# Graph propagation, then an LSTM with a weight set chosen per step

A Trainium2 kernel in raw Bass, and a series of changes to it. Each change is traced through the code, then its result is given.

The kernel builds a dense 1280 × 1280 adjacency, runs ten propagation iterations over 10 row tiles held in `O0` and `O1`, and then projects the gate inputs of an LSTM for four weight sets into DRAM. The recurrent phase runs 1250 steps. In each step the vector engine chooses a set in `choose`, the tensor engine multiplies `hparts` by that set's `WH` into `gate_ps`, and `cell` together with the scalar engine produces the next state in `hparts`. Buffers of the recurrent phase, `gateT` the first of them, are allocated after the `project` stack has released `wst`, `wih` and `gstage`. Counting semaphores such as `h_ready`, `logits_mm`, `pick_ready` and `gates_mm` order the engines, and one count normally stands for one step.

## The inputs

The reference program's inputs, by name, type and shape:

~~~text
x: float32 [1250, 512]
src: int32 [21250]
dst: int32 [21250]
edge_weight: float32 [21250]
L0_gnn_alpha: float32 [1]
L0_gnn_beta: float32 [1]
L0_gnn_sigma: float32 [1]
L0_ffn_W_ih: float32 [4, 2048, 512]
L0_ffn_W_hh: float32 [4, 2048, 512]
L0_ffn_b_ih: float32 [4, 2048]
L0_ffn_b_hh: float32 [4, 2048]
L0_ffn_W_sel: float32 [4, 1536]
L0_ffn_b_sel: float32 [4]
~~~

## The kernel

This version passes the check below. Parts that the changes do not touch are left out, as marked.

~~~python
import concourse.bass as bass
from concourse import mybir
from contextlib import ExitStack
def gnn_then_selected_lstm(
    nc: bass.Bass,
    x: bass.AP,
    src_main: bass.AP,
    src_tail: bass.AP,
    dst_main: bass.AP,
    dst_tail: bass.AP,
    ew_main: bass.AP,
    ew_tail: bass.AP,
    scalars: bass.AP,
    w_ih: bass.AP,
    w_hh: bass.AP,
    b_ih: bass.AP,
    b_hh: bass.AP,
    w_sel_state: bass.AP,
    w_sel_x: bass.AP,
    out: bass.AP,
):
    f32, f16, i32, u32 = mybir.dt.float32, mybir.dt.float16, mybir.dt.int32, mybir.dt.uint32
    ALU, ACT, AX = mybir.AluOpType, mybir.ActivationFunctionType, mybir.AxisListType
    P = 128
    N, D = x.shape
    RT = -(-N // P)
    NP = RT * P
    LAST = N - (RT - 1) * P
    KC = D // P
    S = w_sel_x.shape[2]
    G = 4
    SUB = D // P
    EC = src_main.shape[1]
    ET = src_tail.shape[0]
    ECP = -(-(EC + 1) // 2) * 2
    NN = NP * NP
    CW = NN // P + 1
    ITERS = 10
    COLS = [(c, min(512, NP - c)) for c in range(0, NP, 512)]
    TB = 250
    TBN = N // TB
    TG = 25
    NBLK = N // TG
    EPS = 1e-5
    A, B = 11, 13
    GATE_SCALE = float(2 ** (A + B + 1))
    W_COLS = S * KC * 4 * D
    adj = [nc.dram_tensor(f"adjacency_{b}", (P * CW,), f32, kind="Internal").ap() for b in range(2)]
    gx_dram = nc.dram_tensor("gate_inputs", (S, P, N, G * SUB), f32, kind="Internal").ap()
    lx_dram = nc.dram_tensor("logit_inputs", (NP, S), f32, kind="Internal").ap()
    pick_dram = nc.dram_tensor("guessed_sets", (NP,), i32, kind="Internal").ap()
    x1_dram = nc.dram_tensor("x1_rows", (NP, D), f32, kind="Internal").ap()
    ctx = ExitStack()
    with ctx:
        def sb(name, shape, dt, where=ctx):
            return where.enter_context(nc.sbuf_tensor(name, shape, dt))
        def sem(name):
            return ctx.enter_context(nc.semaphore(name))
        ident = sb("ident", [P, P], f32)
        ones = sb("ones", [P, P], f32)
        xT = sb("xT", [P, KC, NP], f32)
        scal = sb("scal", [1, 3 + S], f32)
        scal_b = sb("scal_b", [P, 3 + S], f32)
# ... lines 64 to 66 left out
        rstd = sb("rstd", [P, RT], f32)
        square = sb("square", [P, RT], f32)
        root = sb("root", [P, RT], f32)
        newton = sb("newton", [P, RT], f32)
        ramp = sb("ramp", [P, S], f32)
        biases = sb("biases", [P, S * G * SUB], f32)
        bias2 = sb("bias2", [P, S * G * SUB], f32)
        wselx = sb("wselx", [P, KC, S], f32)
        wsel = sb("wsel", [P, S, 2 * SUB], f32)
        lx_t = sb("lx_t", [P, RT, S], f32)
# ... lines 77 to 79 left out
        with ExitStack() as graph:
            X = sb("X", [P, RT, D], f32, graph)
# ... lines 82 to 108 left out
        XB = Adj1[:, 0:RT * D].rearrange("p (t d) -> p t d", t=RT)
        WH = sb("WH", [P, S * KC, 2, 4, D], f16)
        with ExitStack() as project:
            wst = sb("wst", [P, 2, 2, D], f32, project)
            wih = sb("wih", [P, G, KC, D], f32, project)
            gstage = sb("gstage", [P, TB, G * SUB], f32, project)
        gateT = sb("gateT", [P, G * SUB, 33], f32)
# ... lines 116 to 120 left out
        hfull = sb("hfull", [P, SUB], f32)
        hparts = sb("hparts", [P, SUB, 17], f16)
        lprod = sb("lprod", [P, S, 2 * SUB + 1], f32)
        lpart = sb("lpart", [P, S], f32)
        lmax = sb("lmax", [1, 1], f32)
        lmark = sb("lmark", [1, S], f32)
        pick = sb("pick", [1, 1], i32)
        hist = xT
        gblk = sb("gblk", [P, 2, S, TG, G * SUB], f32)
        lx_row = sb("lx_row", [1, NP, S], f32)
        pick_row = sb("pick_row", [1, NP], i32)
        x1_t = sb("x1_t", [P, 2, D], f32)
        out_t = sb("out_t", [P, 2, D], f32)
        ps = ctx.enter_context(nc.psum_tensor("ps", [P, 8, 512], f32))
        gate_ps = ps[:, 0, :]
        logit_ps = ps[0:1, 1, 0:S]
        x_in = sem("x_in")
        square_ready = sem("square_ready")
        root_ready = sem("root_ready")
        edges_in = sem("edges_in")
        adj_zeroed = sem("adj_zeroed")
        places_free = [sem(f"places_free{b}") for b in range(2)]
        small_in = sem("small_in")
        zero_set = sem("zero_set")
        consts = sem("consts")
        masks = sem("masks")
        v = sem("v")
        a = sem("a")
        scal_mm = sem("scal_mm")
        ab_ready = sem("ab_ready")
        xn_ready = sem("xn_ready")
        trans_mm = sem("trans_mm")
# ... lines 153 to 172 left out
        o_part = sem("o_part")
        o_ready = sem("o_ready")
        x1_ready = sem("x1_ready")
        x1_out = sem("x1_out")
# ... lines 177 to 220 left out
        EIT = ECP // 2
        NCH = len(COLS)
        TQ = [(q, min(4, RT - q)) for q in range(0, RT, 4)]
        NTQ = KC * len(TQ)
        block = ctx.enter_context(nc.Block())
        @block.sync
        def _(sp):
# ... lines 228 to 241 left out
            sp.dma_start(lx_dram.rearrange("(t p) s -> p t s", p=P), lx_t[:, :, :]).then_inc(lx_out, 16)
            sp.dma_start(pick_dram.rearrange("(t p) -> p t", p=P), pick_t[:, :], allow_slow_non_contiguous=True).then_inc(lx_out, 16)
            sp.wait_ge(x1_out, 16)
            sp.wait_ge(graph_free, 1)
            for g in range(G):
                sp.dma_start(wih[:, g, :, :].rearrange("p k n -> p (k n)"), w_ih[:, 0, g, :]).then_inc(wih_in[g], 16)
            def store(s, tb):
                sp.wait_ge(proj_out, sp.snap((s * TBN + tb + 1) * (G * SUB) + 8))
                sp.dma_start(gx_dram[bass.ds(s, 1), :, bass.ds(tb * TB, TB), :].rearrange("a p t c -> p (a t c)"),
                             gstage[:, :, :].rearrange("p t c -> p (t c)")).then_inc(gx_stored, 16)
            with sp.Fori(0, S - 1) as s:
                with sp.Fori(0, TBN - 1) as tb:
                    store(s, tb)
                for g in range(G):
                    sp.wait_ge(proj_mm, sp.snap((s * TBN + TBN - 1) * (G * SUB) + (g + 1) * SUB))
                    sp.dma_start(wih[:, g, :, :].rearrange("p k n -> p (k n)"),
                                 w_ih[:, bass.ds(s + 1, 1), g, :].rearrange("p a n -> p (a n)")).then_inc(wih_in[g], 16)
                store(s, TBN - 1)
            with sp.Fori(0, TBN) as tb:
                store(S - 1, tb)
            sp.wait_ge(gx_stored, 16 * (S * TBN + 1))
            sp.wait_ge(lx_out, 32)
            for b in range(2):
                sp.wait_ge(whh_low[b], S * KC + 1)
            sp.dma_start(lx_row[0:1, :, :], lx_dram.rearrange("(a t) s -> a t s", a=1)).then_inc(rows_in, 16)
            sp.dma_start(pick_row[0:1, :], pick_dram.rearrange("(a t) -> a t", a=1)).then_inc(rows_in, 16)
            def load_block(t0, b):
                sp.dma_start(gblk[:, b, :, :, :].rearrange("p s t c -> p s (t c)"),
                             gx_dram[:, :, bass.ds(t0, TG), :].rearrange("s p t c -> p s (t c)")).then_inc(gblk_in[b], 16)
            for b in range(2):
                load_block(b * TG, b)
            with sp.Fori(1, NBLK // 2) as i:
                n = sp.snap(i)
                for b in range(2):
                    sp.wait_ge(gblk_used[b], n)
                    load_block(i * (2 * TG) + b * TG, b)
            for t in range(RT):
                b = t % 2
                if t >= 2:
# ... lines 281 to 285 left out
        def _(pool):
            pool.wait_ge(consts, 1)
            pool.affine_select(out=below[:, :], in_=ones[:, :], compare_op=ALU.is_gt, fill=0.0, base=0,
                               pattern=[[-1, P]], channel_multiplier=1).then_inc(masks, 1)
            pool.affine_select(out=not_ident[:, :], in_=ones[:, :], compare_op=ALU.not_equal, fill=0.0, base=0,
                               pattern=[[-1, P]], channel_multiplier=1).then_inc(masks, 1)
            pool.wait_ge(consts, 2)
            pool.affine_select(out=ident[:, :], in_=ident[:, :], compare_op=ALU.not_equal, fill=1.0, base=0,
                               pattern=[[-1, P]], channel_multiplier=1).then_inc(masks, 1)
            pool.iota(dump_i[:, :], pattern=[[0, 1]], base=NN, channel_multiplier=1).then_inc(masks, 1)
            last_word = pool.alloc_register("last_word")
            pool.reg_mov(last_word, P * CW - 1)
            pool.wait_ge(adj_zeroed, 32)
            for b in range(2):
                pool.sem_inc(places_free[b], 1)
            with pool.Fori(0, EIT) as i:
                n = pool.snap(i + 1)
                n16 = pool.snap(i * 16 + 16)
                for b in range(2):
                    pool.wait_ge(places_ready[b], n)
                    pool.wait_ge(edge_out[b], n)
                    pool.sem_inc(scatter_seen, 1)
                    pool.indirect_dma_start(
                        out=adj[b].rearrange("(n a) -> n a", a=1),
                        out_offset=bass.IndirectOffsetOnAxis(ap=where_[:, b, :], axis=0),
                        in_=total[:, b, :], in_offset=None, compute_op=ALU.add,
                        bounds_check=last_word, oob_is_err=True).then_inc(scattered[b], 16)
                for b in range(2):
                    pool.wait_ge(scattered[b], n16)
# ... lines 315 to 317 left out
            with pool.Fori(0, S * KC) as i:
                n = pool.snap(i + 1)
                for b in range(2):
                    pool.wait_ge(whh_high[b], n)
                    pool.tensor_tensor(WH[:, bass.ds(i, 1), 1, 2 * b:2 * b + 2, :].rearrange("p a j n -> p (a j n)"),
                                       wst[:, b, :, :].rearrange("p j n -> p (j n)"),
                                       WH[:, bass.ds(i, 1), 0, 2 * b:2 * b + 2, :].rearrange("p a j n -> p (a j n)"),
                                       ALU.subtract).then_inc(whh_low[b], 1)
            pool.wait_ge(rows_in, 32)
            pool.wait_ge(lx_ready, 2)
            pool.tensor_copy(lprod[0:1, :, 2 * SUB], lx_row[0:1, 0, :]).then_inc(lx0_set, 1)
            with pool.Fori(0, N) as t:
                n = pool.snap(t + 1)
                pool.wait_ge(lpart_ready, n)
                pool.tensor_copy(lprod[0:1, :, 2 * SUB:2 * SUB + 1].rearrange("a s c -> a (s c)"),
                                 lx_row[0:1, bass.ds(t + 1, 1), :].rearrange("a t s -> a (t s)")).then_inc(lx_next, 1)
                pool.wait_ge(h_full, n)
                pool.tensor_copy(hist[:, :, bass.ds(t, 1)].rearrange("p s t -> p (s t)"), hfull[:, :]).then_inc(hist_free, 1)
        @block.scalar
        def _(act):
            chain = [0]
            def link(ins):
                chain[0] += 1
                ins.then_inc(a, 1)
                act.wait_ge(a, chain[0])
# ... lines 343 to 354 left out
            def take_root(n):
                act.wait_ge(square_ready, n)
                act.activation(root[:, :], square[:, :], ACT.Sqrt).then_inc(root_ready, 1)
            take_root(1)
            take_root(2)
            def evacuate_transposes(first):
                for k in range(KC):
                    for q, (r0, m) in enumerate(TQ):
                        i = first + k * len(TQ) + q
                        act.wait_ge(trans_mm, i + 1)
                        act.activation(xT[:, k, r0 * P:(r0 + m) * P], ps[:, i % 8, 0:m * P], ACT.Copy).then_inc(trans_out, 1)
            evacuate_transposes(0)
            act.wait_ge(ab_ready, 3)
            for r in range(RT):
                for c, (c0, m) in enumerate(COLS):
# ... lines 370 to 372 left out
                    if r >= 2:
                        act.wait_ge(adj_ready, r - 1)
                    act.activation(sim[:, r % 2, c0:c0 + m], ps[:, 2 + 3 * (r % 2) + c, 0:m], ACT.Exp,
                                   scale=ab[:, 3:4]).then_inc(sim_exp, 1)
            take_root(3)
            evacuate_transposes(NTQ)
            act.wait_ge(x1_out, 16)
            act.wait_ge(graph_free, 1)
            w_v = w_hh.rearrange("p (c b n) -> p c b n", c=S * KC, b=2)
            with act.Fori(0, S * KC) as i:
                n = act.snap(i + 1)
                n2 = act.snap(i * 2 + 2)
                n16 = act.snap(i * 16 + 16)
                for b in range(2):
                    act.wait_ge(whh_low[b], n)
                    act.dma_start(wst[:, b, :, :].rearrange("p j n -> p (j n)"),
                                  w_v[:, bass.ds(i, 1), b, :].rearrange("p a n -> p (a n)")).then_inc(whh_in[b], 16)
                for b in range(2):
                    act.wait_ge(whh_in[b], n16)
                    act.activation(wst[:, b, :, 0:3 * P], wst[:, b, :, 0:3 * P], ACT.Copy, scale=float(2 ** (A - 1))).then_inc(whh_scaled[b], 1)
                    act.activation(wst[:, b, :, 3 * P:D], wst[:, b, :, 3 * P:D], ACT.Copy, scale=float(2 ** A)).then_inc(whh_scaled[b], 1)
                for b in range(2):
                    act.wait_ge(whh_scaled[b], n2)
                    act.activation(WH[:, bass.ds(i, 1), 0, 2 * b:2 * b + 2, :].rearrange("p a j n -> p (a j n)"),
                                   wst[:, b, :, :].rearrange("p j n -> p (j n)"), ACT.Copy).then_inc(whh_high[b], 1)
            with act.Fori(0, NBLK // 2) as i:
                nb = act.snap(i * 16 + 16)
                for b in range(2):
                    act.wait_ge(gblk_in[b], nb)
                    with act.Fori(0, TG) as tl:
                        n = act.snap(i * (2 * TG) + tl + (b * TG + 1))
                        act.wait_ge(pick_ready, n)
                        act.sem_inc(pick_seen, 1)
                        r = act.value_load(pick[0:1, 0:1], min_val=1, max_val=S)
                        act.activation(gateT[:, :, 32:33].rearrange("p c a -> p (c a)"),
                                       gblk[:, b, bass.ds(r - 1, 1), bass.ds(tl, 1), :].rearrange("p s t c -> p (s t c)"),
                                       ACT.Copy).then_inc(gx_set, 1)
                        act.wait_ge(gates_ready, n)
                        act.activation(acts[:, 0:G * SUB], gates[:, :], ACT.Tanh, scale=1.0 / GATE_SCALE).then_inc(acts_ready, 1)
                        act.wait_ge(c_ready, n)
                        act.activation(tanc[:, :], acts[:, G * SUB:G * SUB + SUB], ACT.Tanh, scale=0.5).then_inc(tanc_ready, 1)
                    act.sem_inc(gblk_used[b], 1)
            for t in range(RT):
                b = t % 2
# ... lines 417 to 420 left out
        def _(dve):
            chain = [0]
            def link(ins):
                chain[0] += 1
                ins.then_inc(v, 1)
                dve.wait_ge(v, chain[0])
            dve.memset(X[:, RT - 1, :], 0.0).then_inc(zero_set, 1)
            dve.memset(Adj1[:, :], 0.0).then_inc(zero_set, 1)
            dve.memset(ones[:, :], 1.0).then_inc(consts, 1)
            dve.memset(ident[:, :], 0.0).then_inc(consts, 1)
            dve.memset(src_i[:, :], 0)
# ... lines 432 to 435 left out
            dve.wait_ge(scal_mm, 1)
            dve.tensor_copy(scal_b[:, :], ps[:, 7, 0:3 + S]).then_inc(scal_mm, 1)
            dve.wait_ge(ab_ready, 2)
            dve.tensor_scalar(ab[:, 3:4], ab[:, 2:3], 0.25, None, ALU.mult).then_inc(ab_ready, 1)
            roots = [0]
            def inverse_root(to):
                roots[0] += 1
                dve.sem_inc(square_ready, 1)
                dve.wait_ge(root_ready, roots[0])
                link(dve.reciprocal(to[:, :], root[:, :]))
                link(dve.tensor_tensor(newton[:, :], to[:, :], to[:, :], ALU.mult))
                link(dve.tensor_tensor(newton[:, :], newton[:, :], square[:, :], ALU.mult))
                link(dve.tensor_scalar(newton[:, :], newton[:, :], -0.5, 1.5, ALU.mult, ALU.add))
                link(dve.tensor_tensor(to[:, :], to[:, :], newton[:, :], ALU.mult))
            def layernorm_stats():
                for r in range(RT):
                    dve.bn_stats(stats[:, r, :], X[:, r, :]).then_inc(v, 1)
                    chain[0] += 1
                dve.wait_ge(v, chain[0])
                for r in range(RT):
                    dve.bn_aggr(mv[:, r, :], stats[:, r, :]).then_inc(v, 1)
                    chain[0] += 1
                dve.wait_ge(v, chain[0])
                link(dve.tensor_scalar(square[:, :], mv[:, :, 1], EPS, None, ALU.add))
                inverse_root(rstd)
# ... lines 461 to 482 left out
            with dve.Fori(0, EIT) as i:
# ... lines 484 to 488 left out
                for b in range(2):
                    dve.wait_ge(kr_ready[b], n)
                    dve.tensor_scalar(same[:, b, :], ps[:, 2 * b, 0:P], kcol[b], None, ALU.is_equal).then_inc(same_ready[b], 1)
                    dve.scalar_tensor_tensor(out=junk[:, b, :], in0=ps[:, 2 * b, 0:P], scalar=kcol[b], in1=below[:, :],
                                             op0=ALU.is_equal, op1=ALU.mult, accum_out=earlier[:, b:b + 1]).then_inc(earlier_ready[b], 1)
# ... lines 494 to 497 left out
                for b in range(2):
# ... lines 499 to 501 left out
                    dve.wait_ge(total_mm[b], n)
                    dve.tensor_copy(total[:, b, :], ps[:, 2 * b + 1, 0:1]).then_inc(edge_out[b], 1)
            dve.wait_ge(adj_in, 32)
            for r in range(RT):
                dve.tensor_tensor(Adj[:, r, :], Adj[:, r, :], Adj1[:, r * NP:(r + 1) * NP], ALU.add).then_inc(adj_sum, 1)
            for r in range(RT):
                c = r // 4
                q = r * P - COLS[c][0]
                dve.wait_ge(sim_mm, NCH * r + c + 1)
                blk = ps[:, 2 + 3 * (r % 2) + c, q:q + P]
                dve.tensor_tensor(blk, blk, not_ident[:, :], ALU.mult).then_inc(sim_masked, 1)
                dve.wait_ge(adj_sum, r + 1)
                dve.wait_ge(sim_exp, NCH * (r + 1))
                dve.tensor_tensor(Adj[:, r, :], Adj[:, r, :], sim[:, r % 2, :], ALU.mult).then_inc(adj_ready, 1)
            dve.wait_ge(deg_mm, 1)
            link(dve.tensor_scalar(den[:, :], ps[:, 0, 0:RT], ab[:, 0:1], ab[:, 1:2], ALU.mult, ALU.add))
            link(dve.tensor_scalar(den[:, :], den[:, :], ab[:, 0:1], None, ALU.add))
            link(dve.reciprocal(den[:, :], den[:, :]))
            link(dve.tensor_scalar(adn[:, :], den[:, :], ab[:, 0:1], None, ALU.mult))
            link(dve.tensor_scalar(bdn[:, :], den[:, :], ab[:, 1:2], None, ALU.mult))
            for r in range(RT):
                link(dve.tensor_scalar(XB[:, r, :], O0[:, r, :], bdn[:, r:r + 1], None, ALU.mult))
            dve.sem_inc(prop_ready, 1)
            with dve.Fori(0, ITERS // 2) as i:
                for half, (old, new) in enumerate(((O0, O1), (O1, O0))):
                    for r in range(RT):
                        dve.scalar_tensor_tensor(out=new[:, r, :], in0=old[:, r, :], scalar=adn[:, r:r + 1], in1=XB[:, r, :],
                                                 op0=ALU.mult, op1=ALU.add).then_inc(o_part, 1)
                    for r in range(RT):
                        n = dve.snap(i * (2 * RT) + (half * RT + r + 1))
                        dve.wait_ge(o_part, n)
                        dve.wait_ge(prop_mm, n)
                        dve.scalar_tensor_tensor(out=new[:, r, :], in0=ps[:, r % 8, :], scalar=adn[:, r:r + 1], in1=new[:, r, :],
                                                 op0=ALU.mult, op1=ALU.add).then_inc(o_ready, 1)
                    dve.wait_ge(o_ready, n)
            dve.wait_ge(o_ready, ITERS * RT)
            for r in range(RT):
                link(dve.tensor_tensor(X[:, r, :], X[:, r, :], O0[:, r, :], ALU.add))
            dve.sem_inc(x1_ready, 1)
            layernorm_stats()
            for r in range(RT):
                dve.tensor_scalar(O1[:, r, :], X[:, r, :], mv[:, r, 0:1], rstd[:, r:r + 1], ALU.subtract, ALU.mult).then_inc(y_ready, 1)
            dve.wait_ge(small_in, 16 * 5)
            dve.wait_ge(lx_mm, 1)
            bsel = scal_b[:, 3:3 + S].rearrange("p (a s) -> p a s", a=1).broadcast_to([P, RT, S])
            link(dve.tensor_tensor(lx_t[:, :, :], ps[:, 0, 0:RT * S].rearrange("p (t s) -> p t s", s=S), bsel, ALU.add))
            link(dve.memset(lx_t[0:1, 0, :], 0.0))
            link(dve.memset(lx_t[0:1, 0, 0:1], 1.0))
            link(dve.tensor_reduce(lx_m[:, :], lx_t[:, :, :], AX.X, ALU.max))
            link(dve.tensor_tensor(lx_w[:, :, :], lx_t[:, :, :], lx_m[:, :].rearrange("p (t a) -> p t a", a=1).broadcast_to([P, RT, S]), ALU.is_ge))
# ... lines 552 to 557 left out
            link(dve.tensor_scalar(wsel[:, :, 0:SUB], wsel[:, :, 0:SUB], 0.5, None, ALU.mult))
            link(dve.tensor_scalar(wsel[:, :, SUB:2 * SUB], wsel[:, :, SUB:2 * SUB], float(2.0 ** -(B + 1)), None, ALU.mult))
            dve.wait_ge(graph_free, 1)
            dve.wait_ge(x1_out, 16)
            dve.sem_inc(proj_out, 8)
            dve.sem_inc(gx_stored, 16)
            with dve.Fori(0, S) as s:
                with dve.Fori(0, TBN) as tb:
                    stored = dve.snap((s * TBN + tb) * 16 + 16)
                    for c in range(G * SUB):
                        if c == 0:
                            dve.wait_ge(gx_stored, stored)
                        dve.wait_ge(proj_mm, dve.snap((s * TBN + tb) * (G * SUB) + (c + 1)))
                        dve.tensor_scalar(gstage[:, :, c], ps[:, c % 8, 0:TB], GATE_SCALE if c // SUB == 3 else GATE_SCALE / 2,
                                          biases[:, bass.ds(s * (G * SUB) + c, 1)], ALU.mult, ALU.add).then_inc(proj_out, 1)
            for b in range(2):
                dve.wait_ge(whh_low[b], S * KC + 1)
            dve.wait_ge(gx_stored, 16 * (S * TBN + 1))
            dve.wait_ge(proj_mm, S * TBN * G * SUB)
            dve.wait_ge(proj_out, S * TBN * G * SUB + 8)
            link(dve.memset(gateT[:, :, :], 0.0))
            link(dve.memset(gate_ps, 0.0))
            link(dve.memset(acts[:, G * SUB:G * SUB + SUB], 0.0))
            link(dve.memset(lprod[:, :, :], 0.0))
            dve.sem_inc(lx_ready, 1)
            dve.memset(hparts[:, :, :], 0.0).then_inc(h_ready, 1)
            dve.sem_inc(hist_free, 1)
            dve.wait_ge(lx0_set, 1)
            dve.tensor_reduce(lpart[:, :], lprod[:, :, :], AX.X, ALU.add).then_inc(lpart_ready, 1)
            def choose(n):
                dve.wait_ge(logits_mm, n)
                dve.tensor_reduce(lmax[:, :], logit_ps, AX.X, ALU.max).then_inc(lmax_ready, 1)
                dve.wait_ge(lmax_ready, n)
                dve.scalar_tensor_tensor(out=lmark[:, :], in0=logit_ps, scalar=lmax[:, 0:1], in1=ramp[0:1, :],
                                         op0=ALU.is_ge, op1=ALU.mult).then_inc(lmark_ready, 1)
                dve.wait_ge(lmark_ready, n)
                dve.tensor_reduce(pick[:, :], lmark[:, :], AX.X, ALU.max).then_inc(pick_ready, 1)
            def cell(n):
                dve.wait_ge(gates_mm, n)
                dve.transpose(gateT[:, :, 0:32], gate_ps.rearrange("p (c q) -> p c q", q=32)).then_inc(turned, 1)
                dve.wait_ge(turned, n)
                dve.wait_ge(gx_set, n)
# ... lines 600 to 611 left out
                dve.wait_ge(tanc_ready, n)
                dve.tensor_tensor(hparts[:, :, 0], osig[:, :], tanc[:, :], ALU.mult).then_inc(h_high, 1)
                dve.wait_ge(hist_free, n)
                dve.tensor_tensor(hfull[:, :], osig[:, :], tanc[:, :], ALU.mult).then_inc(h_full, 1)
                dve.wait_ge(h_high, n)
                dve.wait_ge(h_full, n)
                dve.tensor_tensor(hparts[:, :, 16], hfull[:, :], hparts[:, :, 0], ALU.subtract).then_inc(h_ready, 1)
            def logit_parts(n):
                dve.tensor_tensor(lprod[:, :, SUB:2 * SUB], hfull[:, :].rearrange("p (a c) -> p a c", a=1).broadcast_to([P, S, SUB]),
                                  wsel[:, :, SUB:2 * SUB], ALU.mult).then_inc(lprod_h, 1)
                dve.wait_ge(lprod_c, n)
                dve.wait_ge(lprod_h, n)
                dve.wait_ge(lx_next, n)
                dve.tensor_reduce(lpart[:, :], lprod[:, :, :], AX.X, ALU.add).then_inc(lpart_ready, 1)
            choose(1)
            with dve.Fori(0, N - 1) as t:
# ... lines 628 to 648 left out
        def _(pe):
            pe.wait_ge(consts, 1)
            pe.wait_ge(small_in, 16 * 5)
            nc.tensor.matmul(ps[:, 7, 0:3 + S], ones[0:1, :], scal[0:1, :], start=True, stop=True).then_inc(scal_mm, 1)
            pe.wait_ge(masks, 4)
            pe.wait_ge(scal_mm, 2)
            def transposes(src, first, ready, want):
                for k in range(KC):
                    for q, (r0, m) in enumerate(TQ):
                        i = first + k * len(TQ) + q
                        if i >= 8:
                            pe.wait_ge(trans_out, i - 7)
                        for r in range(r0, r0 + m):
                            if k == 0:
                                pe.wait_ge(ready, r + 1)
                            last = nc.tensor.transpose(ps[:, i % 8, (r - r0) * P:(r - r0 + 1) * P],
                                                       src[:, r, k * P:(k + 1) * P], ident[:, :])
                        last.then_inc(trans_mm, 1)
            transposes(O1, 0, xn_ready, 0)
            pe.wait_ge(trans_out, NTQ)
            with pe.Fori(0, EIT) as i:
                n = pe.snap(i + 1)
                for b in range(2):
                    pe.wait_ge(kd_ready[b], n)
                    nc.tensor.matmul(ps[:, 2 * b, 0:P], ones[:, :], kdiag[:, b, :], start=True, stop=True).then_inc(kr_ready[b], 1)
                for b in range(2):
                    pe.wait_ge(same_ready[b], n)
                    nc.tensor.matmul(ps[:, 2 * b + 1, 0:1], same[:, b, :], ew[:, bass.ds(i * 2 + b, 1)],
                                     start=True, stop=True).then_inc(total_mm[b], 1)
            pe.wait_ge(edge_out[0], EIT)
            pe.wait_ge(edge_out[1], EIT)
            for r in range(RT):
                for c, (c0, m) in enumerate(COLS):
                    if r >= 2:
                        pe.wait_ge(sim_exp, NCH * (r - 2) + c + 1)
                    for k in range(KC):
                        last = nc.tensor.matmul(ps[:, 2 + 3 * (r % 2) + c, 0:m], xT[:, k, r * P:(r + 1) * P],
                                                xT[:, k, c0:c0 + m], start=(k == 0), stop=(k == KC - 1))
                    last.then_inc(sim_mm, 1)
            pe.wait_ge(adj_ready, RT)
            for r in range(RT):
                for c in range(RT):
                    last = nc.tensor.matmul(ps[:, 0, r:r + 1], Adj[:, c, r * P:(r + 1) * P], ones[:, 0:1],
                                            start=(c == 0), stop=(c == RT - 1))
            last.then_inc(deg_mm, 1)
            pe.wait_ge(prop_ready, 1)
            with pe.Fori(0, ITERS // 2) as i:
                for half, old in enumerate((O0, O1)):
                    if half == 1:
                        pe.wait_ge(o_ready, pe.snap(i * (2 * RT) + RT))
                    for r in range(RT):
                        if r >= 8:
                            pe.wait_ge(o_ready, pe.snap(i * (2 * RT) + (half * RT + r - 7)))
                        for c in range(RT):
                            last = nc.tensor.matmul(ps[:, r % 8, :], Adj[:, c, r * P:(r + 1) * P], old[:, c, :],
                                                    start=(c == 0), stop=(c == RT - 1))
                        last.then_inc(prop_mm, 1)
                pe.wait_ge(o_ready, pe.snap(i * (2 * RT) + 2 * RT))
            transposes(O1, NTQ, y_ready, 0)
            pe.wait_ge(trans_out, 2 * NTQ)
            pe.sem_inc(graph_free, 1)
            for t in range(RT):
                for k in range(KC):
                    last = nc.tensor.matmul(ps[:, 0, t * S:(t + 1) * S], xT[:, k, t * P:(t + 1) * P], wselx[:, k, :],
                                            start=(k == 0), stop=(k == KC - 1))
            last.then_inc(lx_mm, 1)
            pe.wait_ge(lx_ready, 1)
            with pe.Fori(0, S) as s:
                n16 = pe.snap(s * 16 + 16)
                with pe.Fori(0, TBN) as tb:
                    for g in range(G):
                        pe.wait_ge(wih_in[g], n16)
                        for u in range(SUB):
                            c = g * SUB + u
                            done = pe.snap((s * TBN + tb) * (G * SUB) + (c + 1))
                            pe.wait_ge(proj_out, done)
                            for k in range(KC):
                                last = nc.tensor.matmul(ps[:, c % 8, 0:TB], wih[:, g, k, u * P:(u + 1) * P],
                                                        xT[:, k, bass.ds(tb * TB, TB)], start=(k == 0), stop=(k == KC - 1))
                            last.then_inc(proj_mm, 1)
            for b in range(2):
                pe.wait_ge(whh_low[b], S * KC + 1)
            def products(s, n):
                for k in range(KC):
                    for part in range(2):
                        for j in range(4):
                            last = nc.tensor.matmul(gate_ps[32 * j:32 * j + 17, :], hparts[:, k, :], WH[:, s * KC + k, part, j, :],
                                                    start=(k == 0 and part == 0), stop=(k == KC - 1 and part == 1),
                                                    tile_position=(0, 32 * j))
                last.then_inc(gates_mm, 1)
            r = pe.alloc_register("chosen")
            with pe.Fori(0, N) as t:
                n = pe.snap(t + 1)
                pe.wait_ge(lpart_ready, n)
                nc.tensor.matmul(logit_ps, ones[:, 0:1], lpart[:, :], start=True, stop=True).then_inc(logits_mm, 1)
                pe.wait_ge(h_ready, n)
                pe.wait_ge(pick_ready, n)
                pe.sem_inc(pick_seen, 1)
                pe.reg_load(r, pick[0:1, 0:1])
                with pe.If_lt(r, 3):
                    with pe.If_lt(r, 2):
                        products(3, n)
                    with pe.Else():
                        products(2, n)
                with pe.Else():
                    with pe.If_lt(r, 4):
                        products(1, n)
                    with pe.Else():
                        products(0, n)
            pe.wait_ge(hist_free, N + 1)
            for t in range(RT):
                rows = P if t < RT - 1 else LAST
                if t >= 2:
                    pe.wait_ge(out_sum, SUB * (t - 1))
                for s in range(SUB):
                    last = nc.tensor.transpose(ps[0:rows, 2 + t % 2, s * P:(s + 1) * P], hist[:, s, t * P:t * P + rows], ident[:, :])
                last.then_inc(out_mm, 1)
def kernel(**inputs):
    import numpy as np
    import concourse.bacc as bacc
    from concourse import mybir as mb
    from concourse.bass_utils import run_bass_kernel_spmd
    get = {k: np.asarray(val) for k, val in inputs.items()}
    P, D, S = 128, get["x"].shape[1], get["L0_ffn_W_ih"].shape[0]
    edges = get["src"].shape[0]
    main = edges // P * P
    order = [0, 1, 3, 2]
    def cut(a):
        return a[:main].reshape(P, main // P), a[main:].reshape(edges - main, 1)
    def by_unit(a):
        a = a.reshape(S, 4, 4, 4, 32)[::-1, order]
        return a.transpose(2, 4, 0, 1, 3).reshape(P, S * 16)
# ... lines 781 to 803 left out
    for name, a in arrays.items():
        a = np.ascontiguousarray(a)
        given[f"in_{name}"] = a
        args.append(nc.dram_tensor(f"in_{name}", a.shape, mb.dt.from_np(a.dtype), kind="ExternalInput").ap())
    out = nc.dram_tensor("out_rows", get["x"].shape, mb.dt.from_np(get["x"].dtype), kind="ExternalOutput").ap()
# ... lines 809 to 812 left out
~~~

## The check

Each version is built for the chip and then run in the instruction-level simulator with its race detector on. The run must end, and the outputs must be finite and agree with the reference within bounds. A version can fail by a data race (a PSUM bank conflict among them), a semaphore race, a deadlock, NaN or inf, wrong values, a read of memory that it has not written, or a refusal by the build. The simulator fills memory that was never written with NaN and refuses most reads of bytes that still belong to an earlier tile.

## Change 1, to the kernel above

~~~diff
--- before.py
+++ after.py
@@ -42,6 +42,7 @@
     TG = 25
     NBLK = N // TG
     EPS = 1e-5
+    WARM = 7
     A, B = 11, 13
     GATE_SCALE = float(2 ** (A + B + 1))
     W_COLS = S * KC * 4 * D
@@ -134,6 +135,7 @@
         ps = ctx.enter_context(nc.psum_tensor("ps", [P, 8, 512], f32))
         gate_ps = ps[:, 0, :]
         logit_ps = ps[0:1, 1, 0:S]
+        seal_ps = ps[0:1, 2, 0:1]
         x_in = sem("x_in")
         square_ready = sem("square_ready")
         root_ready = sem("root_ready")
@@ -395,6 +397,7 @@
                     act.wait_ge(whh_scaled[b], n2)
                     act.activation(WH[:, bass.ds(i, 1), 0, 2 * b:2 * b + 2, :].rearrange("p a j n -> p (a j n)"),
                                    wst[:, b, :, :].rearrange("p j n -> p (j n)"), ACT.Copy).then_inc(whh_high[b], 1)
+            act.activation(root[:, :], square[:, :], ACT.Tanh)
             with act.Fori(0, NBLK // 2) as i:
                 nb = act.snap(i * 16 + 16)
                 for b in range(2):
@@ -729,32 +732,50 @@
             for b in range(2):
                 pe.wait_ge(whh_low[b], S * KC + 1)
             def products(s, n):
+                pe.wait_ge(h_ready, n)
                 for k in range(KC):
                     for part in range(2):
+                        if k == 1 and part == 0:
+                            pe.wait_ge(lpart_ready, n)
+                            nc.tensor.matmul(logit_ps, ones[:, 0:1], lpart[:, :], start=True, stop=True).then_inc(logits_mm, 1)
                         for j in range(4):
-                            last = nc.tensor.matmul(gate_ps[32 * j:32 * j + 17, :], hparts[:, k, :], WH[:, s * KC + k, part, j, :],
+                            nc.tensor.matmul(gate_ps[32 * j:32 * j + 17, :], hparts[:, k, :], WH[:, s * KC + k, part, j, :],
                                                     start=(k == 0 and part == 0), stop=(k == KC - 1 and part == 1),
                                                     tile_position=(0, 32 * j))
-                last.then_inc(gates_mm, 1)
-            r = pe.alloc_register("chosen")
-            with pe.Fori(0, N) as t:
-                n = pe.snap(t + 1)
-                pe.wait_ge(lpart_ready, n)
-                nc.tensor.matmul(logit_ps, ones[:, 0:1], lpart[:, :], start=True, stop=True).then_inc(logits_mm, 1)
-                pe.wait_ge(h_ready, n)
-                pe.wait_ge(pick_ready, n)
-                pe.sem_inc(pick_seen, 1)
-                pe.reg_load(r, pick[0:1, 0:1])
-                with pe.If_lt(r, 3):
-                    with pe.If_lt(r, 2):
+            passes = pe.alloc_register("passes")
+            step = pe.alloc_register("step")
+            guess = pe.alloc_register("guess")
+            chosen = pe.alloc_register("chosen")
+            pe.reg_mov(passes, N)
+            pe.reg_mov(step, 1)
+            pe.wait_ge(rows_in, 32)
+            pe.sem_inc(pick_seen, 1)
+            pe.reg_load(guess, pick_row[0:1, 0:1])
+            with pe.Fori(0, passes):
+                n = pe.snap(step, min_val=1, max_val=N)
+                with pe.If_lt(guess, 3):
+                    with pe.If_lt(guess, 2):
                         products(3, n)
                     with pe.Else():
                         products(2, n)
                 with pe.Else():
-                    with pe.If_lt(r, 4):
+                    with pe.If_lt(guess, 4):
                         products(1, n)
                     with pe.Else():
                         products(0, n)
+                pe.wait_ge(pick_ready, n)
+                pe.sem_inc(pick_seen, 1)
+                pe.reg_load(chosen, pick[0:1, 0:1])
+                with pe.If_eq(chosen, guess):
+                    nc.tensor.matmul(seal_ps, hparts[:, 0, 0:1], hparts[:, 0, 0:1], start=True, stop=True).then_inc(gates_mm, 1)
+                    for _ in range(WARM):
+                        nc.tensor.matmul(ps[0:17, 2, :], hparts[:, 0, :], WH[:, 0, 0, 0, :], start=True, stop=True)
+                    pe.reg_load(guess, pick_row[0:1, bass.ds(n, 1)])
+                    pe.reg_add(step, step, 1)
+                with pe.Else():
+                    pe.sem_inc(logits_mm, -1)
+                    pe.reg_mov(guess, chosen)
+                    pe.reg_add(passes, passes, 1)
             pe.wait_ge(hist_free, N + 1)
             for t in range(RT):
                 rows = P if t < RT - 1 else LAST
~~~

The recurrent loop now runs its gate products on a guessed set, repeats them when `pick` differs, and follows each accepted step with seven extra matmuls that take `hparts` as an operand. Two things are to be checked: whether every read of `hparts` by those matmuls precedes the vector engine's next write to it, and whether `gates_mm` rises only once the accepted products in `gate_ps` are complete.

The seven matmuls of `for _ in range(WARM):` take `hparts[:, 0, :]` as an operand and carry no `.then_inc`. The last count posted before them is the seal's `.then_inc(gates_mm, 1)`, and that count lets `cell` pass `dve.wait_ge(gates_mm, n)`. From there the vector and scalar engines proceed through `gates_ready`, `c_ready` and `tanc_ready`, none of which the tensor engine raises.

`cell` then writes `hparts[:, :, 0]`, and afterwards `hparts[:, :, 16]`. Both columns lie inside the 17 that the seven matmuls read in group 0. The write to column 0 is issued first, so it is the first access with no order against those reads; column 16 is a second one. Elapsed time alone stands between them, and the detector does not take that for an order.

`gates_mm` itself is sound. A rejected pass posts nothing to it, and the seal follows the 32 gate matmuls of the accepted pass. The Trainium skill's page "TensorE: Matmul & The Clock Gate" states that matmuls complete in program order, so `gate_ps` is complete at the count. The run fails on `hparts`.

Verdict: it fails with a data race.

Result: the version failed with a data race.

~~~text
RaceCondition: Single-core race (core 0)
WRITE(hparts) without proper synchronization with prior op READ(hparts) which is PE instruction #2998, but this WRITE is only synchronized with PE instructions through #2991.
Prior Instruction I-2536 :  PE Matmult out=[dt.float32@ps_set+1024:[[4096, 17], [1, 512]]] in=[dt.float16@WH_set:[[65536, 128], [1, 512]], dt.float16@hparts_set:[[68, 128], [1, 17]]] start_tensor_calc=True stop_tensor_calc=True tile_size=(128, 32) tile_position=(0, 0) 
Current Instruction I-1414 : DVE TensorTensor wait:S[tanc_ready]>=R[DVE_tmp_1398] out=[dt.float16@hparts_set:[[68, 128], [17, 4]]] in=[dt.float32@osig_set:[[4, 128], [1, 4]], dt.float32@tanc_set:[[4, 128], [1, 4]]] op=AluOpType.mult  update:S[h_high]++1
~~~

## Change 2, to the kernel above

~~~diff
--- before.py
+++ after.py
@@ -533,7 +533,7 @@
                         dve.wait_ge(prop_mm, n)
                         dve.scalar_tensor_tensor(out=new[:, r, :], in0=ps[:, r % 8, :], scalar=adn[:, r:r + 1], in1=new[:, r, :],
                                                  op0=ALU.mult, op1=ALU.add).then_inc(o_ready, 1)
-                    dve.wait_ge(o_ready, n)
+                dve.wait_ge(o_ready, n)
             dve.wait_ge(o_ready, ITERS * RT)
             for r in range(RT):
                 link(dve.tensor_tensor(X[:, r, :], X[:, r, :], O0[:, r, :], ALU.add))
~~~

The vector engine's wait on `o_ready` at the end of each propagation half moves out one level, so it runs once per pair of halves. Two things are to be checked: whether the second half's writes to `O0` come after the tensor engine's first-half reads of it, and whether the vector engine's first-half writes to `O1` are complete before its second half reads them.

In the first half `old` is `O0`, and the tensor engine posts `prop_mm` once per row tile after ten matmuls. The vector engine's last wait of that half, at r = 9, is `dve.wait_ge(prop_mm, n)` with n = 20i + 10, so all 100 matmuls have read `O0` before the second half writes it. That place holds.

The second half opens with ten `scalar_tensor_tensor` instructions that read `old[:, r, :]`, now `O1`, with no wait between them. `O1`'s final values carry `o_ready`, which the vector engine now awaits only after both halves. One indirect path remains: the tensor engine at r = 9 waited for `o_ready` of 20i + 2, so `prop_mm` of 20i + 10 proves tiles 0 and 1 complete. Tile 2 is proved by nothing, and its read races with its write.

The Trainium skill's page "VectorE: DVE Perf Modes" reports stale reads between consecutive instructions, removed by one intervening instruction. Nine intervene here, so by that measurement a chip would read correct data; the detector still requires the semaphore.

Verdict: it fails with a data race.

Result: the version failed with a data race.

~~~text
RaceCondition: Single-core race (core 0)
READ(O1) without proper synchronization with prior op WRITE(O1) which is DVE instruction #1149, but this READ is only synchronized with DVE instructions through #1148.
Prior Instruction I-990 : DVE TensorScalarPtr wait:S[prop_mm]>=R[DVE_tmp_986] out=[dt.float32@O1_set+1024:[[5120, 128], [1, 512]]] in=[dt.float32@ps_set+1024:[[4096, 128], [1, 512]], dt.float32@adn_set+2:[[10, 128], [1, 1]], dt.float32@O1_set+1024:[[5120, 128], [1, 512]]] op0=AluOpType.mult reverse0=False op1=AluOpType.add reverse1=False apply_transpose=False is_tensor_scalar_addr=False is_scalar_tensor_tensor=True is_tensor_tensor_scan=False negate_second_output=False  update:S[o_ready]++1
[cut]
~~~

## Change 3, to the kernel above

~~~diff
--- before.py
+++ after.py
@@ -42,6 +42,7 @@
     TG = 25
     NBLK = N // TG
     EPS = 1e-5
+    WARM = 3
     A, B = 11, 13
     GATE_SCALE = float(2 ** (A + B + 1))
     W_COLS = S * KC * 4 * D
@@ -134,6 +135,7 @@
         ps = ctx.enter_context(nc.psum_tensor("ps", [P, 8, 512], f32))
         gate_ps = ps[:, 0, :]
         logit_ps = ps[0:1, 1, 0:S]
+        seal_ps = ps[0:1, 2, 0:1]
         x_in = sem("x_in")
         square_ready = sem("square_ready")
         root_ready = sem("root_ready")
@@ -395,6 +397,7 @@
                     act.wait_ge(whh_scaled[b], n2)
                     act.activation(WH[:, bass.ds(i, 1), 0, 2 * b:2 * b + 2, :].rearrange("p a j n -> p (a j n)"),
                                    wst[:, b, :, :].rearrange("p j n -> p (j n)"), ACT.Copy).then_inc(whh_high[b], 1)
+            act.activation(root[:, :], square[:, :], ACT.Tanh)
             with act.Fori(0, NBLK // 2) as i:
                 nb = act.snap(i * 16 + 16)
                 for b in range(2):
@@ -729,32 +732,50 @@
             for b in range(2):
                 pe.wait_ge(whh_low[b], S * KC + 1)
             def products(s, n):
+                pe.wait_ge(h_ready, n)
                 for k in range(KC):
                     for part in range(2):
+                        if k == 1 and part == 0:
+                            pe.wait_ge(lpart_ready, n)
+                            nc.tensor.matmul(logit_ps, ones[:, 0:1], lpart[:, :], start=True, stop=True).then_inc(logits_mm, 1)
                         for j in range(4):
-                            last = nc.tensor.matmul(gate_ps[32 * j:32 * j + 17, :], hparts[:, k, :], WH[:, s * KC + k, part, j, :],
+                            nc.tensor.matmul(gate_ps[32 * j:32 * j + 17, :], hparts[:, k, :], WH[:, s * KC + k, part, j, :],
                                                     start=(k == 0 and part == 0), stop=(k == KC - 1 and part == 1),
                                                     tile_position=(0, 32 * j))
-                last.then_inc(gates_mm, 1)
-            r = pe.alloc_register("chosen")
-            with pe.Fori(0, N) as t:
-                n = pe.snap(t + 1)
-                pe.wait_ge(lpart_ready, n)
-                nc.tensor.matmul(logit_ps, ones[:, 0:1], lpart[:, :], start=True, stop=True).then_inc(logits_mm, 1)
-                pe.wait_ge(h_ready, n)
-                pe.wait_ge(pick_ready, n)
-                pe.sem_inc(pick_seen, 1)
-                pe.reg_load(r, pick[0:1, 0:1])
-                with pe.If_lt(r, 3):
-                    with pe.If_lt(r, 2):
+            passes = pe.alloc_register("passes")
+            step = pe.alloc_register("step")
+            guess = pe.alloc_register("guess")
+            chosen = pe.alloc_register("chosen")
+            pe.reg_mov(passes, N)
+            pe.reg_mov(step, 1)
+            pe.wait_ge(rows_in, 32)
+            pe.sem_inc(pick_seen, 1)
+            pe.reg_load(guess, pick_row[0:1, 0:1])
+            with pe.Fori(0, passes):
+                n = pe.snap(step, min_val=1, max_val=N)
+                with pe.If_lt(guess, 3):
+                    with pe.If_lt(guess, 2):
                         products(3, n)
                     with pe.Else():
                         products(2, n)
                 with pe.Else():
-                    with pe.If_lt(r, 4):
+                    with pe.If_lt(guess, 4):
                         products(1, n)
                     with pe.Else():
                         products(0, n)
+                pe.wait_ge(pick_ready, n)
+                pe.sem_inc(pick_seen, 1)
+                pe.reg_load(chosen, pick[0:1, 0:1])
+                with pe.If_eq(chosen, guess):
+                    nc.tensor.matmul(seal_ps, hparts[:, 0, 0:1], hparts[:, 0, 0:1], start=True, stop=True).then_inc(gates_mm, 1)
+                    for _ in range(WARM):
+                        nc.tensor.matmul(ps[:, 2, :], WH[:, 0, 0, 0, 0:P], WH[:, 0, 0, 0, :], start=True, stop=True)
+                    pe.reg_load(guess, pick_row[0:1, bass.ds(n, 1)])
+                    pe.reg_add(step, step, 1)
+                with pe.Else():
+                    pe.sem_inc(logits_mm, -1)
+                    pe.reg_mov(guess, chosen)
+                    pe.reg_add(passes, passes, 1)
             pe.wait_ge(hist_free, N + 1)
             for t in range(RT):
                 rows = P if t < RT - 1 else LAST
~~~

The tensor engine now computes gates from a guessed set, repeats on a mismatch with `pick`, and after each match issues three extra matmuls that read only `WH` and write PSUM bank 2. Two things are to be checked: whether no other engine has an access to bank 2 outstanding when those matmuls write it, and whether lowering `logits_mm` on a mismatch keeps `choose` in step.

Bank 2 was last read by another engine in the projection, where `ps[:, c % 8, 0:TB]` selects it for c = 2 and c = 10. The vector engine passes `dve.wait_ge(proj_out, S * TBN * G * SUB + 8)`, 320 + 8 = 328, before the memset that raises `h_ready` to 1, and `products` begins with `pe.wait_ge(h_ready, n)`. Within a step `choose` reads `logit_ps` in bank 1 and `cell` transposes `gate_ps` in bank 0. The output transposes into bank 2 are later tensor-engine work. The operands come from `WH`, finished at `whh_low` of 17, so the seal remains the tensor engine's last reader of `hparts` in the step.

`logits_mm` goes from n−1 to n in the first pass, and `choose` runs once on it. `pe.wait_ge(pick_ready, n)` follows both of its reads of `logit_ps`. A mismatch then returns the count to n−1, and the repeat brings it to n while the vector engine needs the seal's `gates_mm` for `cell`. The next `choose` needs n+1, which only the next step's matmul posts, so the two engines stay in step.

Verdict: it passes the check.

Result: the version passed the check.
